# A change to a kernel

A Trainium2 kernel in raw Bass. Each change is traced through the code before it is run; then its result is given, and at the end why.

## The inputs

From the reference program:

~~~python
kernel_name = 'mk_seq_postln_d1_jaxref_r8_4b2c8f'
~~~

The reference program's inputs, by name, type and shape:

~~~text
L0_attn_hidden: float32 [4, 1024, 128]
L0_attn_norm1_w: float32 [128]
L0_attn_norm2_w: float32 [128]
L0_attn_g_wq: float32 [128, 128]
L0_attn_g_kv_down: float32 [128, 32]
L0_attn_g_k_up: float32 [32, 32]
L0_attn_g_v_up: float32 [32, 32]
L0_attn_g_wo: float32 [128, 128]
L0_attn_l_wq: float32 [128, 128]
L0_attn_l_wk: float32 [128, 32]
L0_attn_l_wv: float32 [128, 32]
L0_attn_l_wo: float32 [128, 128]
L0_ffn_sg_w: float32 [256, 128]
L0_ffn_su_w: float32 [256, 128]
L0_ffn_sd_w: float32 [128, 256]
L0_ffn_router_w: float32 [8, 128]
L0_ffn_routing_bias: float32 [8]
L0_ffn_wg: float32 [8, 256, 128]
L0_ffn_wu: float32 [8, 256, 128]
L0_ffn_wd: float32 [8, 128, 256]
~~~

## The kernel

This version passes the check below. Parts that the changes do not touch are left out, as marked.

~~~python
from contextlib import ExitStack
import concourse.bass as bass
from concourse import mybir
F32 = mybir.dt.float32
U32 = mybir.dt.uint32
F16 = mybir.dt.float16
ALU = mybir.AluOpType
ACT = mybir.ActivationFunctionType
AX = mybir.AxisListType
P = 128
D = 128
HEADS, GROUPS, HD = 16, 4, 8
REP = HEADS // GROUPS
B, S = 4, 1024
TPB = S // P
TILES = B * TPB
WINDOW = 32
CT = 4
CN = CT * P
CHUNKS = TILES // CT
QK = (HEADS + GROUPS) * HD
KV = GROUPS * HD
PROJ = QK + KV
VW = 32
EXPERTS, FF = 8, 256
UNITS = (1 + EXPERTS) * FF // P
WEIGHTS = 2 * FF + FF // P * D
EXPERT_LOADS, LOCAL_LOADS = 5, 5
RMS_EPS, LN_EPS = 1e-6, 1e-5
BANK = 512
# ... lines 31 to 33 left out
SLOT_COLS = 2 * BANK
RING_SLOTS, PROB_SLOTS = 2, 6
SIDES = 2
LAG, SHUT_LAG, BAND_LAG, MASK_AT = 2, 4, 4, 2
KEYS = 32
BLOCKS_OF_KEYS = S // KEYS
# ... lines 40 to 45 left out
LAST_LOCALS = 4
POST, LAST_POST = 3, 2
VALUE_BATCHES, QUERY_BATCHES = 3, 3
SHARES = 3
FINAL = SHARES - 1
SHARE_CHUNKS = (4, 2, 2)
SHARE_TILES = tuple(CT * n for n in SHARE_CHUNKS)
TILES_SO_FAR = tuple(sum(SHARE_TILES[:n + 1]) for n in range(SHARES))
SHARE_FIRST = (0,) + TILES_SO_FAR[:-1]
POSITIONS = 2 * TILES + EXPERTS
SHARE_ENDS = tuple(2 * tiles - EXPERTS for tiles in TILES_SO_FAR[:-1]) + (POSITIONS,)
SHARE_BEGINS = (0,) + SHARE_ENDS[:-1]
SHARE_POSITIONS = tuple(end - begin for begin, end in zip(SHARE_BEGINS, SHARE_ENDS))
# ... lines 59 to 61 left out
LISTS = tuple(EXPERTS * (2 if part else 1) for part in range(SHARES))
LATE = CHUNKS - 2
TO_ROW, FIRST_EXPERT, GAIN_AT, WEIGHT = range(D, D + 4)
ROW = D + 4
SCAN, ENDS = 8, 8
SHIFTS = tuple(tuple(2 ** n for n in range(6) if 2 ** n < tiles) for tiles in SHARE_TILES)
END_SHIFTS = tuple(tuple(2 ** n for n in range(6) if 2 ** n < entries) for entries in LISTS)
ROUTE = [(0, "route_add"), (1, "route_stats"), (2, "route_moments"), (4, "route_power"), (8, "route_token"), (10, "route_turn"), (12, "route_move"), (14, "route_logits"), (15, "route_bias")]
CHOOSE = [(17, "choose_exp"), (18, "choose", "prob"), (19, "choose", "first"), (20, "choose", "second"),
          (21, "choose", "third"), (22, "choose", "weights"), (23, "choose_rank"), (24, "choose", "totals"), (25, "choose", "scan"),
# ... lines 72 to 78 stand in the diff
                        (26, "choose", "weights"), (28, "choose_rank"), (34, "choose", "totals"), (34, "choose", "scan"),
                        (35, "choose", "slots"), (35, "choose", "slot1"), (36, "choose", "slot2")]
          + [(43 + i, "send", i) for i in range(SENT_INSIDE)]]
# ... lines 82 to 103 left out
SIDE_MOVES = {"turn_tokens": "move_tokens", "project": "rotate", "turn_values": "move_values", "turn_parts": "move_parts",
              "route_turn": "route_move", "route_logits": "route_bias", "choose_rank": "choose"}
# ... lines 106 to 108 left out
ROUTE_CONSTANTS_AT, ROUTE_MADE = 20, 11
CONSTANT_NAMES = ("rank", "numbers", "regions", "first_slots", "origins", "origins_twice", "multiples")
CONSTANT_SIZES = (EXPERTS, max(SHARE_POSITIONS), EXPERTS, EXPERTS, EXPERTS + 1, 2 * EXPERTS + 1, EXPERTS * (CAPACITY + 1))
# ... lines 112 to 117 stand in the diff
    def __call__(self, name, instruction, *operands):
        before = self.value(nth(self.steps, name) - 1)
        if not isinstance(before, int) or before:
# ... lines 121 to 124 left out
def choice_tiles(sb):
    most, positions, entries = max(SHARE_TILES), max(SHARE_POSITIONS), max(LISTS)
# ... lines 127 to 137 left out
def choose(dve, st, v, part, p_dve, ranked, stage):
    step = Steps(dve, P_DVE[part], p_dve, lambda n: n)
    tiles, positions, begin, entries = SHARE_TILES[part], SHARE_POSITIONS[part], SHARE_BEGINS[part], LISTS[part]
# ... lines 141 to 146 left out
    top1, first, top2, total, slot1, slot2 = (
# ... lines 148 to 256 left out
    order, step, local = [], 0, iter((1, b, qt) for b in range(B) for qt in range(TPB))
# ... lines 258 to 281 left out
def attention_layers(nc, st):
# ... lines 283 to 289 left out
    for n, (tile, kt, pair, step) in enumerate(order):
# ... lines 291 to 297 left out
    for when, _, _, tile, _ in weighed_in:
# ... lines 299 to 302 left out
    QTILES = len(tiles)
# ... lines 304 to 308 left out
    slot_step = [step for _, _, _, step in order]
# ... lines 310 to 315 left out
    N = len(slots)
# ... lines 317 to 321 left out
    weighing_of = {}
    for w, (q, kt, n) in enumerate(weighings):
        weighing_of[n] = w
# ... lines 325 to 327 left out
    project_at, added_step = {}, []
# ... lines 329 to 332 left out
    before = {}
    for q in sorted(range(QTILES), key=first_weighed.get):
        before[q] = next((p for p in sorted(range(QTILES), key=first_weighed.get, reverse=True)
                          if bank_of[p] == bank_of[q] and first_weighed[p] < first_weighed[q]), None)
# ... lines 337 to 340 left out
    def stages_beside(starts, route_starts=()):
        beside = {}
# ... lines 343 to 345 left out
        for chunk, start in zip(CHUNK_ORDER, starts):
# ... lines 347 to 351 left out
    def banks_of(starts, route_starts=()):
        bank_for, free_from, beside = {}, [min(starts)] * SIDES, stages_beside(starts, route_starts)
# ... lines 354 to 377 left out
    for chunk, start in zip(CHUNK_ORDER, starts):
        needed = min(slot_step[n] for n, (q, _, _) in enumerate(slots) if tiles[q][:2] == chunk[:2] and tiles[q][2] // CT == chunk[2])
        assert start + PREPARE_STEPS <= needed, (chunk, start, needed)
    route_starts = []
    for k, (_, b, c) in enumerate(ROUTED):
        start = max(ROUTE_AT[k], added_step[position[1, b, c * CT + CT - 1]] + 1)
        while banks_of(starts, route_starts + [start]) is None:
# ... lines 385 to 391 stand in the diff
    with ExitStack() as ctx:
        def sb(name, shape, dt=F32):
            return ctx.enter_context(nc.sbuf_tensor(name, shape, dt))
        def ps(name, shape, dt=F32):
            return ctx.enter_context(nc.psum_tensor(name, shape, dt))
        def sem(name):
            return ctx.enter_context(nc.semaphore(name))
        def two(name, shape, dt=F32):
            return [sb(f"{name}{p}", shape, dt) for p in range(2)]
        qs, ks, kd, va, vd = (st[k] for k in ("qs", "ks", "kd", "va", "vd"))
# ... lines 402 to 406 left out
        ps_s = ps("ps_s", [P, RING_SLOTS * SLOT_COLS])
        ps_v = [ps(f"ps_v{p}", [P, REP, P]) for p in range(2)]
# ... lines 409 to 411 left out
        def scores_at(n, at_col, width):
            first = n % RING_SLOTS * SLOT_COLS + at_col
            return ps_s[:, first:first + width]
        def probs_at(n, at_col, width):
            first = n % PROB_SLOTS * SLOT_COLS + at_col
            return prob[:, first:first + width]
# ... lines 418 to 432 left out
        sq, xn, xt = sb("sq", [P, CT, D]), sb("xn", [P, CT, D]), sb("xt", [P, CN])
        roped, tsin, sqh = (sb(n, [P, CT * QK]) for n in ("roped", "tsin", "sqh"))
        hs, hi, head_spare = (sb(n, [P, CT * QK // HD]) for n in ("hs", "hi", "head_spare"))
        v_rows, k_rows = sb("v_rows", [P, CT, KV]), sb("k_rows", [P, CN], F16)
# ... lines 437 to 443 stand in the diff
            sem(n) for n in ("sums_turned", "inverses", "heads_ready", "heads_turned", "y_ready", "added"))
        squared, summed, logged, inverted = (sem(n) for n in ("squared", "summed", "logged", "inverted"))
        xn_ready, xt_turned, xt_ready, projected, rope, roped_ready = (
            sem(n) for n in ("xn_ready", "xt_turned", "xt_ready", "projected", "rope", "roped_ready"))
        head_squared, head_logged, head_inverted, norm, split, paired, turned, parts_out = (
            sem(n) for n in ("head_squared", "head_logged", "head_inverted", "norm", "split", "paired",
                             "turned", "parts_out"))
        values_turned, values_out, keys_out = (sem(n) for n in ("values_turned", "values_out", "keys_out"))
        rows_cleared = sem("rows_cleared")
        r_loaded, r_dve, r_powered, r_turned, r_moved, r_logits, route_made = (
            sem(n) for n in ("r_loaded", "r_dve", "r_powered", "r_turned", "r_moved", "r_logits",
# ... lines 455 to 459 left out
        values_cleared, band_made, cleared = (sem(n) for n in ("values_cleared", "band_made", "cleared"))
        def after(engine, semaphore, value):
            if value > 0:
                engine.wait_ge(semaphore, value)
# ... lines 464 to 468 left out
            return TURNS * k + (TURNS - 1, 0, 1).index(j) + 1
        def route_value(k, name):
# ... lines 471 to 476 stand in the diff
            tiles = SHARE_TILES[part_of_chunk[chunk_number[chunk]]]
            return ps_p[bank_for[chunk, "choose_rank"]][:, 0:2 * tiles * EXPERTS].rearrange(
                "p (k t e) -> p k t e", k=2, e=EXPERTS)
        def batch_weighed(layer, b):
            return max(tile_weighed[position[layer, b, qt]] for qt in range(TPB))
# ... lines 482 to 488 left out
        def at_every_step(attend, stages):
            for s in STEPS_ALL:
                attend(s)
# ... lines 492 to 497 stand in the diff
            for b in range(1, B):
                of = slice(b * TPB, (b + 1) * TPB)
                sp.dma_start(x[:, of, :], st["hidden_tiles"][:, of, :]).then_inc(st["x_loaded"][b], 16)
            for name in ("weights", "w_router", "bias", "constants", "ids"):
# ... lines 502 to 516 left out
        def _(pool):
            newest, sent = [], [0] * FINAL
            def issued(semaphore, value):
                newest[:] = [(semaphore, value)]
            def square(chunk, k):
                layer, b, c = chunk
                if layer:
                    pool.wait_ge(added, position[0, b, c * CT + CT - 1] + 1)
# ... lines 525 to 530 left out
            def scale(chunk, k):
                pool.wait_ge(summed, SUM * (k + 1))
                after(pool, xt_turned, k)
                pool.tensor_tensor(xn[:], x[:, tiles_of(chunk), :], rstd[:].unsqueeze(2).to_broadcast([P, CT, D]),
                                   ALU.mult).then_inc(xn_ready, 1)
# ... lines 536 to 603 left out
            def shut_later(n):
                pool.wait_ge(exped, n + 1)
# ... lines 606 to 609 left out
            def make_route():
                pool.memset(half[:], -0.5).then_inc(route_made, 1)
                pool.memset(st["ones"][:], 1.0).then_inc(route_made, 1)
                pool.memset(st["earlier"][:], 1.0).then_inc(route_made, 1)
                for p in range(2):
                    pool.memset(choice["scan"][p][:], 0.0).then_inc(route_made, 1)
                    pool.memset(choice["ends"][p][:], 0.0).then_inc(route_made, 1)
                pool.wait_ge(st["experts_loaded"], 16 * EXPERT_LOADS)
                pool.memset(choice["taken"][:], 0.0).then_inc(route_made, 1)
                pool.tensor_copy(st["marked"][:, :, TO_ROW], st["ids"][:]).then_inc(route_made, 1)
                pool.tensor_copy(choice["base"][:], st["first_slots"]).then_inc(route_made, 1)
# ... lines 621 to 624 left out
            def route_power(chunk, k):
                pool.wait_ge(r_dve, route_value(k, "var_eps"))
                pool.tensor_tensor(r_rstd[:], r_rstd[:], half[:, 0:CT], ALU.pow).then_inc(r_powered, 1)
                issued(r_powered, k + 1)
            def send(chunk, k, i):
# ... lines 630 to 634 left out
                    pool.wait_ge(r_dve, route_value(k, TOKEN))
                t, n = SHARE_FIRST[part] + i // 2, i % 2
                pool.indirect_dma_start(
# ... lines 638 to 643 stand in the diff
                if s in CLEAR_VALUES_AT:
                    clear_values(CLEAR_VALUES_AT[s])
                if s == BAND_AT:
                    make_band()
                if s in CLEAR_BLOCKS_AT:
                    clear_blocks(CLEAR_BLOCKS_AT[s])
                if s == ROUTE_CONSTANTS_AT:
# ... lines 651 to 657 stand in the diff
                act.wait_ge(summed, SUM * k + 2)
                after(act, xn_ready, k)
                act.activation(rstd[:], mean[:], ACT.Ln).then_inc(logged, 1)
# ... lines 661 to 667 left out
            def attend(s):
# ... lines 669 to 672 left out
                if n >= PROB_SLOTS:
                    act.wait_ge(weighed, weighing_of[n - PROB_SLOTS] + 1)
                act.activation(probs_at(n, 0, SLOT_COLS), scores_at(n, 0, SLOT_COLS), ACT.Exp,
# ... lines 676 to 690 stand in the diff
                steps = [(dve.tensor_tensor, spare, value, value, ALU.mult),
                         (dve.tensor_tensor, spare, spare, of, ALU.mult),
                         (dve.tensor_scalar, spare, spare, -0.5 * gain, 1.5 * gain, ALU.mult, ALU.add),
                         (dve.tensor_tensor, value, value, spare, ALU.mult)]
# ... lines 695 to 698 left out
            def sum_squares(chunk, k):
# ... lines 700 to 702 left out
                dve.tensor_scalar(mean[:], mean[:], 1.0 / D, RMS_EPS, ALU.mult, ALU.add).then_inc(summed, 1)
# ... lines 704 to 713 left out
            def rotate(chunk, k, h):
# ... lines 715 to 720 left out
                half = pq.rearrange("p t (h i two) -> p t h i two", i=HD // 2, two=2)
# ... lines 722 to 725 left out
                dve.tensor_tensor(roped[:, cols].rearrange("p (t h d) -> p t h d", t=2, d=HD),
                                  pq.rearrange("p t (h d) -> p t h d", d=HD), cs, ALU.mult).then_inc(rope, 1)
# ... lines 728 to 868 left out
        def _(pe):
# ... lines 870 to 874 left out
            def turn_tokens(chunk, k):
                pe.wait_ge(xn_ready, k + 1)
                take_side(bank_for[chunk, "turn_tokens"], xt_ready, k + 1)
                for t in range(CT):
                    last = pe.transpose(side_tokens(chunk)[:, t * P:(t + 1) * P], xn[:, t, :], ident[:])
                last.then_inc(xt_turned, 1)
            def project_tokens(chunk, k, h):
# ... lines 882 to 885 left out
                for t in range(2):
                    at_col = (2 * h + t) * P
                    last = pe.matmul(side_projected(chunk, h)[:, t, 0:PROJ], xt[:, at_col:at_col + P],
                                     st["wall"][chunk[0]][:], start=True, stop=True)
                last.then_inc(projected, 1)
            def turn_values(chunk, k):
# ... lines 892 to 895 left out
                for b in range(4):
                    last = pe.matmul(side_values(chunk)[:, b], select[:, b].rearrange("p g n -> p (g n)"), v_rows[:],
                                     start=True, stop=True)
                last.then_inc(values_turned, 1)
            def turn_parts(chunk, k, j):
                pe.wait_ge(paired, PAIRINGS * (k + 1))
                take_side(bank_for[chunk, "turn_parts", j], parts_out, turn_value(k, j))
                if j == TURNS - 1:
                    for t in range(CT):
                        last = pe.transpose(side_keys(chunk)[:, t * P:(t + 1) * P],
                                            pairs[:, t, REP].rearrange("p g i d -> p (g i d)"), ident_half[:])
                else:
                    for t in range(2):
                        for r in range(REP):
                            last = pe.transpose(side_parts(chunk, j)[:, r, t * P:(t + 1) * P],
                                                pairs[:, 2 * j + t, r].rearrange("p g i d -> p (g i d)"), ident_half[:])
                last.then_inc(turned, 1)
            def route_turn(chunk, k):
                pe.wait_ge(r_dve, route_value(k, TOKEN))
                take_side(bank_for[chunk, "route_turn"], r_moved, k + 1)
                for t in range(CT):
                    last = pe.transpose(side_route(chunk)[:, t * P:(t + 1) * P], x[:, tiles_of(chunk).start + t, :], ident[:])
                last.then_inc(r_turned, 1)
            def route_logits(chunk, k):
                pe.wait_ge(r_moved, k + 1)
                if not k:
# ... lines 922 to 928 stand in the diff
                part = chosen_after[k]
                picks = choice["picks"][:, 0:SHARE_TILES[part], :]
                pe.wait_ge(p_dve[part], picked(part, "picks"))
                take_side(bank_for[chunk, "choose_rank"], p_dve[part], picked(part, "earlier"))
                pe.matmul(side_ranks(chunk)[:, 0], st["earlier"][:], picks, start=True, stop=True)
                pe.matmul(side_ranks(chunk)[:, 1], st["ones"][:], picks, start=True, stop=True).then_inc(p_ranked[part], 1)
            def score(n):
                q, kt, pair = slots[n]
                layer, b, qt = tiles[q]
                if qt % CT == 0 and (kt == qt and pair == 0 or kt is None):
                    chunk = (layer, b, qt // CT)
                    pe.wait_ge(parts_out, TURNS * (chunk_number[chunk] + 1))
# ... lines 941 to 946 stand in the diff
                        first = qt * P + at_query
                        last = pe.matmul(scores_at(n, at_col, REP * width).rearrange("p (r q) -> p r q", r=REP),
                                         kd[b % 2][:, kb, :], qs[b % QUERY_BATCHES][:, :, first:first + width], start=True,
                                         stop=True)
                    last.then_inc(scored, 1)
                    return
                for j in range(2):
                    g = 2 * pair + j
                    rows = slice(g * KEYS, (g + 1) * KEYS)
                    last = pe.matmul(scores_at(n, j * BANK, BANK).rearrange("p (r q) -> p r q", r=REP),
                                     ks[b % QUERY_BATCHES][rows, kt * P:(kt + 1) * P], qs[b % QUERY_BATCHES][rows, :, qt * P:(qt + 1) * P],
                                     start=True, stop=True)
                last.then_inc(scored, 1)
            def weigh(w):
# ... lines 961 to 967 left out
                else:
                    pe.wait_ge(exped, n + 2)
                if qt % CT == 0 and (kt == qt or layer):
                    chunk = (layer, b, qt // CT)
                    if layer:
# ... lines 973 to 978 stand in the diff
                    pe.wait_ge(added, before[q] + 1)
                if layer:
                    blocks = key_blocks(qt)
                    for m, (kb, at_query, width, at_col) in enumerate(blocks):
                        last = pe.matmul(bank[:, :, at_query:at_query + width], vd[b % 2][:, kb, :],
                                         probs_at(n, at_col, REP * width).rearrange("p (r q) -> p r q", r=REP),
                                         start=m == 0, stop=m == len(blocks) - 1)
                    last.then_inc(weighed, 1)
                    return
                for g in range(GROUPS):
                    last = pe.matmul(bank[g * VW:(g + 1) * VW, :, :], va[b % VALUE_BATCHES][:, kt, g, :],
                                     probs_at(n + g // 2, g % 2 * BANK, BANK).rearrange("p (r q) -> p r q", q=P),
                                     start=w == firsts[q], stop=w == lasts[q])
                last.then_inc(weighed, 1)
            def project_heads(q):
# ... lines 994 to 999 stand in the diff
                if s in project_at:
                    project_heads(project_at[s])
                for w in weigh_at.get(s, []):
# ... lines 1003 to 1016 stand in the diff
MARKED_AT = {ROUTED_AT[m] + 2: m // GROUP for m in range(0, PAIRS, GROUP)}
LATE_BEGIN, LATE_AT = 1, 4
PICK_AT = {1: {"blocks": 4, "ends": 4, "starts": 5, "past": 5, "rows": 6, "experts": 6},
# ... lines 1020 to 1030 stand in the diff
FINAL_SENDS = 6
RESULTS = 4
STEPS = range(0, len(SEQUENCE) + 7)
def expert_phase(nc, ins, out, st):
    x, ident, weights, choice = (st[k] for k in ("x", "ident", "weights", "choice"))
    index, table, x_rows, dispatched = (st[k] for k in ("index", "table", "x_rows", "dispatched"))
    late = slice(LATE * CT, CHUNKS * CT)
# ... lines 1038 to 1043 left out
    with ExitStack() as ctx:
        def sb(name, shape, dt=F32):
            return ctx.enter_context(nc.sbuf_tensor(name, shape, dt))
        def ps(name, shape, dt=F32):
            return ctx.enter_context(nc.psum_tensor(name, shape, dt))
        def sem(name):
            return ctx.enter_context(nc.semaphore(name))
# ... lines 1051 to 1053 left out
        acc = sb("acc", [P, TILES, D])
# ... lines 1055 to 1057 left out
        hidden = [sb(f"hidden{p}", [P, 2, FF]) for p in range(2)]
# ... lines 1059 to 1069 left out
        y_rows = nc.dram_tensor("y_rows", [2 * TILES * P + 2 * EXPERTS * P, D], F32).ap()
# ... lines 1071 to 1090 left out
        def after(engine, semaphore, value):
            if value > 0:
                engine.wait_ge(semaphore, value)
# ... lines 1094 to 1097 left out
        def chunk(c):
            return slice(c * CT, (c + 1) * CT)
# ... lines 1100 to 1118 left out
        def _(sp):
            sp.dma_start(x_in[:], st["hidden_tiles"][:, late, :]).then_inc(x_loaded, 16)
            def load_chosen(half):
                sp.wait_ge(y_sent[half], 16 * 2 * (PAIRS - EARLY_PAIRS if half else EARLY_PAIRS))
                for f in [f for f in GATHERED_AT if (f >= SHARE_CHUNKS[0]) == bool(half)]:
                    of = y_rows[2 * f * CN:2 * (f + 1) * CN, :].rearrange("(t p k) d -> p t k d", p=P, k=2)
# ... lines 1125 to 1141 left out
            for p in range(RESULTS):
                sp.wait_ge(out_stored[p], 16 * CHUNKS // RESULTS)
        @block.gpsimd
        def _(pool):
            def late_power():
                pool.wait_ge(l_dve, nth(LATE_STEPS, "var_eps"))
                pool.tensor_tensor(l_rstd[:], l_rstd[:], st["half"][:], ALU.pow).then_inc(l_powered, 1)
            def dispatch():
                pool.wait_ge(p_dve[FINAL], picked(FINAL, "index2"))
                pool.wait_ge(l_tokens, LATE_TILES)
                for t in range(SHARE_FIRST[FINAL], TILES):
                    for k in range(2):
                        pool.indirect_dma_start(
                            x_rows, bass.IndirectOffsetOnAxis(ap=index[:, t, k:k + 1], axis=0), st["marked"][:, t, :], None
                        ).then_inc(dispatched[FINAL], 16)
            def send_y(m):
                pool.wait_ge(y_out, ROUTED_AT[m] + 1)
                for t in range(2):
                    pool.indirect_dma_start(
                        y_rows, bass.IndirectOffsetOnAxis(ap=to_row[:, m, t:t + 1], axis=0), y[m][:, t, :], None
                    ).then_inc(y_sent[half_of(m)], 16)
            def power(f):
                pool.wait_ge(f_dve[f], nth(END, "var_eps"))
                pool.tensor_tensor(rstd[f][:], rstd[f][:], st["half"][:, 0:CT], ALU.pow).then_inc(f_rstd, 1)
            def dispatch_rest():
                for i in range(SENT_INSIDE, 2 * SHARE_TILES[1]):
# ... lines 1168 to 1170 left out
                    ).then_inc(dispatched[1], 16)
            dispatch_rest()
            late_power()
            for m in range(PAIRS):
                if m == FINAL_SENDS:
                    dispatch()
                send_y(m)
            for f in results:
                power(f)
        @block.scalar
        def _(act):
            def silu(n):
                act.wait_ge(gates, n + 1)
                after(act, hiddens, n - 1)
                act.activation(gated[n % 2][:], gate(n), ACT.Silu).then_inc(silus, 1)
            def move_rows(m):
                act.wait_ge(rows_turned, m + 1)
                after(act, gates, ROUTED_AT[m] - 1)
                act.activation(rows_t[m % 2][:], ps_x[:, 0:2, :], ACT.Copy).then_inc(rows_moved, 1)
            def move_tokens(c):
                act.wait_ge(tokens_turned, TURNED.index(c) + 1)
                act.activation(tokens_t[:, chunk(c), :], ps_x[:], ACT.Copy).then_inc(tokens_moved, 1)
            def move_hidden(n):
                act.wait_ge(h_turned, SEQUENCE[n][1] + 1)
                after(act, downs, n - 1)
                act.activation(hidden_t[n % 2][:], ps_h[:], ACT.Copy).then_inc(h_moved, 1)
# ... lines 1197 to 1208 left out
            def late_tokens():
                act.wait_ge(l_dve, nth(LATE_STEPS, "shift"))
                for t in range(LATE_TILES):
                    of = x[:, LATE * CT + t, :]
                    act.activation(of, of, ACT.Identity, bias=l_shift[:, t:t + 1], scale=l_rstd[:, t:t + 1]).then_inc(l_tokens, 1)
            for c in turned_at(-1):
                move_tokens(c)
            for step in STEPS:
# ... lines 1217 to 1222 left out
                if step == LATE_AT - 1:
                    late_tokens()
                for c in turned_at(step):
                    move_tokens(c)
                if step == LOGITS_AT + 1:
                    act.wait_ge(l_dve, nth(LATE_STEPS, "logit"))
                    act.activation(choice["logits"][FINAL][:], choice["logits"][FINAL][:], ACT.Exp, scale=-1.0).then_inc(p_exped[FINAL], 1)
                for f in [f for f, when in END_AT.items() if when + END_STEPS == step]:
                    normed(f)
                    store_result(f)
        @block.vector
        def _(dve):
            def late_step():
                return Steps(dve, LATE_STEPS, l_dve, lambda n: n)
            def end_step(f):
                return Steps(dve, END, f_dve[f], lambda n: n)
            def end_pair(f, pair):
# ... lines 1240 to 1244 left out
            def multiply(n):
# ... lines 1246 to 1252 left out
                dve.tensor_tensor(to, up(n), gated[n % 2][:], ALU.mult).then_inc(hiddens, 1)
            def move_y(n):
# ... lines 1255 to 1265 left out
                pair = slice(2 * m, 2 * m + 2)
                dve.tensor_tensor(acc[:, pair, :], base[:, pair, :], y_of(n), ALU.add).then_inc(y_out, 1)
# ... lines 1268 to 1270 left out
            def read_marks(g):
# ... lines 1272 to 1278 left out
                of = rows[:, g * GROUP % RING:g * GROUP % RING + GROUP, :, :]
                step("is_first", dve.tensor_tensor, is_first[:], of[:, :, :, FIRST_EXPERT],
                     choice["expert"][:, 2 * g * GROUP:2 * (g + 1) * GROUP].rearrange("p (m t) -> p m t", t=2), ALU.is_equal)
                step("to_row", dve.scalar_tensor_tensor, to_row[:, pairs, :], is_first[:], -1.0, of[:, :, :, TO_ROW], ALU.mult,
                     ALU.add)
                step("gain", dve.tensor_tensor, is_first[:], is_first[:], of[:, :, :, GAIN_AT], ALU.mult)
                step("weight", dve.tensor_tensor, of_weight[:, pairs, :], is_first[:], of[:, :, :, WEIGHT], ALU.add)
# ... lines 1286 to 1294 stand in the diff
                if n < len(SEQUENCE):
                    multiply(n)
                if n in MARKED_AT:
                    read_marks(MARKED_AT[n])
                if 0 <= n - LAST < len(SEQUENCE):
                    move_y(n - LAST)
# ... lines 1301 to 1316 left out
                for part, stage in [(part, stage) for part, at in PICK_AT.items() for stage, when in at.items() if when == n]:
# ... lines 1318 to 1321 left out
                    choose(dve, st, choice, part, p_dve[part], [ps_r[:, 1 + k] for k in range(2)], stage)
                for f in [f for f, when in GATHERED_AT.items() if when == n]:
                    combine(f, n)
                for f in [f for f, when in END_AT.items() if when == n]:
                    if f not in IN_TIME:
                        for pair in range(CT // 2):
                            end_pair(f, pair)
                    end_step(f)("var_eps", dve.tensor_scalar, rstd[f][:], moments[f][:, :, 1], LN_EPS, None, ALU.add)
                for f in [f for f, when in END_AT.items() if when + END_STEPS - 1 == n]:
                    dve.wait_ge(f_rstd, powers.index(f) + 1)
                    end_step(f)("shift", dve.scalar_tensor_tensor, shift[f][:], moments[f][:, :, 0], -1.0, rstd[f][:], ALU.mult,
                                ALU.mult)
        @block.tensor
        def _(pe):
# ... lines 1336 to 1340 left out
            def load_weights(m):
                if m in SHARE_PAIRS:
                    pe.wait_ge(p_dve[part_of(m)], picked(part_of(m), "table"))
                of = ahead[m // GROUP % 2]
# ... lines 1345 to 1347 left out
            def gate_up(n):
# ... lines 1349 to 1354 left out
                if kind == "routed":
                    for t, e in enumerate(weights_at[m]):
                        last = pe.matmul(ps_gu[n % 2][:, t, :], rows_t[m % 2][:, t, :], weights[:, bass.ds(e, 2 * FF)],
                                         start=True, stop=True)
                else:
                    for f in range(2 * FF // P):
                        last = pe.matmul(ps_gu[n % 2][:, f // 2, f % 2 * 2 * P:(f % 2 + 1) * 2 * P],
                                         weights[:, f * P:(f + 1) * P], tokens_t[:, 2 * m:2 * m + 2, :], start=True, stop=True)
                last.then_inc(gates, 1)
            def turn_hidden(n):
                pe.wait_ge(hiddens, n + 1)
                after(pe, h_moved, SEQUENCE[n][1])
                for t in range(2):
                    for f in range(2):
                        last = pe.transpose(ps_h[:, f, t, :], hidden[n % 2][:, t, f * P:(f + 1) * P], ident[:])
                last.then_inc(h_turned, 1)
            def turn_rows(m):
# ... lines 1372 to 1374 left out
                for t in range(2):
                    last = pe.transpose(ps_x[:, t, :], rows[:, m % RING, t, 0:D], ident[:])
                last.then_inc(rows_turned, 1)
            def turn_tokens(c):
                side_free()
                side_moved["tokens"] = (tokens_moved, TURNED.index(c) + 1)
                for t in range(CT):
                    last = pe.transpose(ps_x[:, t, :], x[:, c * CT + t, :], ident[:])
# ... lines 1383 to 1428 left out
def setup_phase(nc, ins, st):
    with ExitStack() as ctx:
# ... lines 1431 to 1433 left out
        loaded, latent_loaded, made, folded = (
            ctx.enter_context(nc.semaphore(n)) for n in ("loaded", "latent_loaded", "made", "folded"))
        block = ctx.enter_context(nc.Block())
        first = [
            (st["norm_w"][0][:], ins["norm1_w"].rearrange("(p a) -> p a", a=1)),
            (st["cos"][0][:], ins["cos_g"].rearrange("(t p) d -> p t d", p=P)),
            (st["sin"][0][:], ins["sin_g"].rearrange("(t p) d -> p t d", p=P)),
            (st["wall"][0][:, 0:D], ins["g_wq"]),
            (st["wo"][0][:], ins["g_wo"]),
# ... lines 1443 to 1482 left out
def program(nc, ins, out):
    with ExitStack() as ctx:
        def sb(name, shape, dt=F32):
            return ctx.enter_context(nc.sbuf_tensor(name, shape, dt))
        st = {
            "marked": sb("marked", [P, TILES, ROW]),
            "ident": sb("ident", [P, P]), "ident_half": sb("ident_half", [P, P], F16),
            "half_band": sb("half_band", [P, 2 * KEYS], F16),
            "band": sb("band", [P, SLOT_COLS], F16),
            "select": sb("select", [P, 4, GROUPS, KEYS]),
# ... lines 1493 to 1498 left out
        st.update(
            weights=sb("weights", [P, (1 + EXPERTS) * WEIGHTS]),
            constants=sb("constants", [P, CONSTANTS]),
            **{n: [ctx.enter_context(nc.semaphore(f"{n}{part}")) for part in range(SHARES)] for n in ("p_dve", "p_exped", "p_ranked")},
            expert_ins=ins, local_loaded=ctx.enter_context(nc.semaphore("local_loaded")), x_loaded=[ctx.enter_context(nc.semaphore(f"x_in_batch{b}")) for b in range(B)],
            choice=choice_tiles(sb), half=sb("half", [P, SHARE_TILES[FINAL]]),
# ... lines 1505 to 1507 left out
            x_rows=nc.dram_tensor("x_rows", [X_BLOCKS * P, ROW], F32).ap(),
            w_router=sb("w_router", [P, EXPERTS]), bias=sb("bias", [P, EXPERTS]),
            experts_loaded=ctx.enter_context(nc.semaphore("experts_loaded")),
            hidden_tiles=ins["hidden"].rearrange("b (t p) d -> p (b t) d", p=P))
# ... lines 1512 to 1515 left out
        st.update(rank=views["rank"], numbers=views["numbers"], regions=views["regions"], first_slots=views["first_slots"],
                  origins=[views["origins"], views["origins_twice"]],
                  multiples=views["multiples"].rearrange("p (e m) -> p e m", e=EXPERTS))
        with ExitStack() as both:
            st.update(
                qs=[both.enter_context(nc.sbuf_tensor(f"qs{b}", [P, REP, S], F16)) for b in range(QUERY_BATCHES)],
# ... lines 1522 to 1572 left out
~~~

## The check

Each version is built for the chip and then run in the instruction-level simulator with its race detector on. The run must end, and the outputs must be finite and agree with the reference within bounds. A version can fail by a data race, a semaphore race, a deadlock, NaN or inf, wrong values, a read of memory that it has not written, or a refusal by the build. The simulator fills memory that was never written with NaN and refuses most reads of bytes that still belong to an earlier tile. The race detector takes semaphore waits and drains, with what follows from them, as order. Queue order serves between TensorE's matmuls and transposes, except in the row-tile case below; on another engine it does not order a compute instruction's write after an earlier compute instruction's read, whatever the distance. It also counts as data races, when nothing orders them, two engines on one PSUM bank and 32-partition quadrant, reads included; two matmuls from different row tiles of one tiling mode into one bank and quadrant; and two Pool instructions in which different Q7 cores both read or both write the same 16 partitions, the cores being counted from each operand's start partition. A wait on an engine's compute instruction covers its earlier compute instructions. Most reads of SBUF or PSUM bytes last written under another tensor's name are refused, padding included.

## Change 1, to the kernel above

~~~diff
--- before.py
+++ after.py
@@ -72,7 +72,7 @@
           (26, "choose", "slots"), (27, "choose", "slot1"), (28, "choose", "slot2"), (29, "choose", "blocks"),
           (30, "choose", "ends"), (31, "choose", "starts"), (32, "choose", "past"), (33, "choose", "rows"),
           (34, "choose", "experts")]
-SENDS_FROM, SENT_INSIDE = 29, 10
+SENDS_FROM, SENT_INSIDE = 29, 7
 SEND = [(SENDS_FROM + i * 3 // 2, "send", i) for i in range(2 * SHARE_TILES[0])]
 INSIDE = [CHOOSE + SEND,
           CHOOSE[:1] + [(17, "choose", "prob"), (17, "choose", "first"), (20, "choose", "second"), (20, "choose", "third"),
@@ -112,6 +112,18 @@
 CONSTANTS = sum(CONSTANT_SIZES)
 CLEAR_ROWS_EVERY, ROWS_CLEARED = 8, EXPERTS + 1
 BAND_STEPS, CLEARS = 17, 2 + GROUPS
+FILLED = {0: (1, 0), 1: (1, 1), 3: (2, 0)}
+FILL_PAIRS = [c * CT // 2 + pair for c in FILLED for pair in range(CT // 2)]
+FILLS = len(FILL_PAIRS)
+FILL_BUFFERS = 4
+FILL = [(6, "fill_gate", 0), (7, "fill_gated", 0), (12, "fill_hidden", 0), (15, "fill_gate", 1), (16, "fill_gated", 1),
+        (18, "fill_gate", 2), (19, "fill_gate", 3), (19, "fill_hidden", 1), (20, "fill_down", 0), (21, "fill_down", 1),
+        (22, "fill_gated", 2), (23, "fill_gated", 3), (23, "fill_moved", 0), (23, "fill_moved", 1), (24, "fill_gate", 4),
+        (25, "fill_gated", 4), (26, "fill_hidden", 2), (27, "fill_hidden", 3), (32, "fill_gate", 5), (33, "fill_gated", 5),
+        (33, "fill_hidden", 4), (34, "fill_hidden", 5), (36, "fill_added", 0), (37, "fill_added", 1)]
+FILL_END = [(1, "fill_down", 2), (1, "fill_down", 3), (1, "fill_moved", 2), (1, "fill_moved", 3), (2, "fill_down", 4),
+            (2, "fill_down", 5), (2, "fill_moved", 4), (2, "fill_moved", 5), (8, "fill_added", 2), (8, "fill_added", 3),
+            (8, "fill_added", 4), (8, "fill_added", 5)]
 class Steps:
     def __init__(self, engine, steps, semaphore, value):
         self.engine, self.steps, self.semaphore, self.value = engine, steps, semaphore, value
@@ -385,7 +397,11 @@
             start += 1
         route_starts.append(start)
     beside, bank_for = stages_beside(starts, route_starts), banks_of(starts, route_starts)
-    STEPS_ALL = range(min(beside), max(max(beside), added_step[-1]) + 1)
+    fills = {}
+    for first, entries in ((starts[-1], FILL), (slot_step[N - LAST_LOCALS], FILL_END)):
+        for when, *stage in entries:
+            fills.setdefault(first + when, []).append(stage)
+    STEPS_ALL = range(min(beside), max(max(beside), max(fills), added_step[-1]) + 1)
     ROPE = ["cosine", "sine_even", "sine_odd", "values"]
     NORM = ["head_sum", "head_mean", "head_square", "head_product", "head_factor", "head_scale", "normed"]
     SUM, SPLITS, PAIRINGS = 6, PARTS, 3
@@ -437,7 +453,12 @@
         pairs = sb("pairs", [P, CT, TURNED, GROUPS, QUARTERS, HD], F16)
         r_in, r_tokens = (sb(n, [P, CT, D]) for n in ("r_in", "r_tokens"))
         r_stats, r_moments, r_rstd = sb("r_stats", [P, CT, 6]), sb("r_moments", [P, CT, 2]), sb("r_rstd", [P, CT])
-        choice, half = st["choice"], st["half"]
+        choice, half, weights = st["choice"], st["half"], st["weights"]
+        fill_gated_to = [vd[0][:, 4 * n:4 * n + 4, :].rearrange("p m d -> p (m d)") for n in range(FILL_BUFFERS)]
+        fill_up_to = [vd[0][:, 4 * n:4 * n + 4, :].rearrange("p m d -> p (m d)") for n in range(FILL_BUFFERS, 2 * FILL_BUFFERS)]
+        fill_hidden_to = [kd[0][:, 8 * n:8 * n + 8, :].rearrange("p m d -> p (m d)").bitcast(F32) for n in range(FILL_BUFFERS)]
+        fill_gates, fill_silus, fill_ups, fill_hiddens, fill_downs, fill_moves, fill_adds = (
+            sem(n) for n in ("fill_gates", "fill_silus", "fill_ups", "fill_hiddens", "fill_downs", "fill_moves", "fill_adds"))
         by_head = pairs[:].rearrange("p t s g i d -> p (t s g) i d")
         scored, exped, shut, banded, weighed = (sem(n) for n in ("scored", "exped", "shut", "banded", "weighed"))
         sums_turned, inverses, heads_ready, heads_turned, y_ready, added = (
@@ -471,6 +492,22 @@
             return k * len(R_STEPS) + nth(R_STEPS, name)
         def side_route(chunk):
             return ps_p[bank_for[chunk, "route_turn"]][:]
+        def routed_tokens(k):
+            if k not in FILLED:
+                return r_tokens[:]
+            b, half_of = FILLED[k]
+            return va[b][:, half_of * CT:(half_of + 1) * CT].rearrange("p t g m -> p t (g m)")
+        def fill_scores(n):
+            return ps_s[:, n % RING_SLOTS * SLOT_COLS:(n % RING_SLOTS + 1) * SLOT_COLS]
+        def fill_tokens(n):
+            first = FILL_PAIRS[n] * 2 % CT
+            return routed_tokens(FILL_PAIRS[n] * 2 // CT)[:, first:first + 2, :]
+        def fill_sums(n):
+            return ps_v[n % 2][:, 0:2, :]
+        def fill_y(n):
+            return probs_at(N - 6 + n // 4, n % 4 * 2 * D, 2 * D).rearrange("p (t d) -> p t d", d=D)
+        def fill_x(n):
+            return x[:, 2 * FILL_PAIRS[n]:2 * FILL_PAIRS[n] + 2, :]
         def side_logits(chunk):
             return ps_p[bank_for[chunk, "route_logits"]][:, 0:CT * EXPERTS].rearrange("p (t e) -> p t e", e=EXPERTS)
         def side_ranks(chunk):
@@ -492,6 +529,9 @@
                 for chunk, name, *where in beside.get(s, []):
                     if name in stages:
                         stages[name](chunk, chunk_number[chunk], *where)
+                for name, n in fills.get(s, []):
+                    if name in stages:
+                        stages[name](n)
         block = ctx.enter_context(nc.Block(no_gpsimd_drain=True))
         @block.sync
         def _(sp):
@@ -638,6 +678,21 @@
                     st["x_rows"], bass.IndirectOffsetOnAxis(ap=st["index"][:, t, n:n + 1], axis=0), st["marked"][:, t, :], None
                 ).then_inc(st["dispatched"][part], 16)
                 sent[part] = 16 * (i + 1)
+            def fill_hidden(n):
+                pool.wait_ge(fill_silus, n + 1)
+                pool.wait_ge(fill_ups, n + 1)
+                after(pool, fill_downs, n - FILL_BUFFERS + 1)
+                if not n:
+                    pool.wait_ge(weighed, batch_weighed(1, 2))
+                pool.tensor_tensor(fill_hidden_to[n % FILL_BUFFERS], fill_up_to[n % FILL_BUFFERS], fill_gated_to[n % FILL_BUFFERS],
+                                   ALU.mult).then_inc(fill_hiddens, 1)
+                issued(fill_hiddens, n + 1)
+            def fill_added(n):
+                pool.wait_ge(fill_moves, n + 1)
+                if not n:
+                    pool.wait_ge(st["dispatched"][0], 16 * 2 * SHARE_TILES[0])
+                pool.tensor_tensor(fill_x(n), fill_x(n), fill_y(n), ALU.add).then_inc(fill_adds, 1)
+                issued(fill_adds, n + 1)
             def attend(s):
                 if s in shut_at:
                     shut_later(shut_at[s])
@@ -651,7 +706,9 @@
                     make_route()
             at_every_step(attend, {"square": square, "scale": scale, "add": add, "square_heads": square_heads,
                                            "pair_parts": pair_parts, "spread_keys": spread_keys,
-                                   "route_power": route_power, "send": send})
+                                   "route_power": route_power, "send": send, "fill_hidden": fill_hidden,
+                                   "fill_added": fill_added})
+            pool.wait_ge(fill_adds, FILLS)
         @block.scalar
         def _(act):
             def invert(chunk, k):
@@ -676,15 +733,31 @@
                                scale=HD ** -0.5 / GAIN ** 2).then_inc(exped, 1)
             def route_move(chunk, k):
                 act.wait_ge(r_turned, k + 1)
-                after(act, r_logits, k)
-                act.activation(r_tokens[:].rearrange("p t d -> p (t d)"), side_route(chunk), ACT.Copy).then_inc(r_moved, 1)
+                if k in FILLED:
+                    act.wait_ge(weighed, batch_weighed(0, FILLED[k][0]))
+                else:
+                    after(act, r_logits, k)
+                act.activation(routed_tokens(k).rearrange("p t d -> p (t d)"), side_route(chunk), ACT.Copy).then_inc(r_moved, 1)
             def choose_exp(chunk, k):
                 logits = choice["logits"][chosen_after[k]]
                 act.wait_ge(r_dve, route_value(k, "logit"))
                 act.activation(logits[:], logits[:], ACT.Exp, scale=-1.0).then_inc(p_exped[chosen_after[k]], 1)
+            def fill_gated(n):
+                act.wait_ge(fill_gates, n + 1)
+                if not n:
+                    act.wait_ge(weighed, batch_weighed(1, 2))
+                after(act, fill_hiddens, n - FILL_BUFFERS + 1)
+                of = fill_scores(n)
+                act.activation(fill_gated_to[n % FILL_BUFFERS], of[:, 0:BANK], ACT.Silu).then_inc(fill_silus, 1)
+                act.activation(fill_up_to[n % FILL_BUFFERS], of[:, BANK:], ACT.Copy).then_inc(fill_ups, 1)
+            def fill_moved(n):
+                act.wait_ge(fill_downs, n + 1)
+                if not n:
+                    act.wait_ge(weighed, weighing_of[N - LAST_LOCALS - 1] + 1)
+                act.activation(fill_y(n), fill_sums(n), ACT.Copy).then_inc(fill_moves, 1)
             nc.scalar.preload_act_table_set("natural_log_exp_and_others")
             at_every_step(attend, {"invert": invert, "invert_heads": invert_heads, "route_move": route_move,
-                                   "choose_exp": choose_exp})
+                                   "choose_exp": choose_exp, "fill_gated": fill_gated, "fill_moved": fill_moved})
         @block.vector
         def _(dve):
             def refine(value, of, spare, semaphore, done, gain=1.0):
@@ -922,7 +995,7 @@
                     pe.wait_ge(st["experts_loaded"], 16 * EXPERT_LOADS)
                 take_side(bank_for[chunk, "route_logits"], r_dve, route_value(k, "logit"))
                 for t in range(CT):
-                    last = pe.matmul(side_logits(chunk)[:, t, :], r_tokens[:, t, :], st["w_router"][:], start=True, stop=True)
+                    last = pe.matmul(side_logits(chunk)[:, t, :], routed_tokens(k)[:, t, :], st["w_router"][:], start=True, stop=True)
                 last.then_inc(r_logits, 1)
             def choose_rank(chunk, k):
                 pe.wait_ge(route_made, ROUTE_MADE)
@@ -941,6 +1014,8 @@
                     if layer:
                         pe.wait_ge(keys_out, GROUPS * (local_number[chunk] + 1))
                 after(pe, exped, n - RING_SLOTS + 1)
+                if n == N - LAST_LOCALS:
+                    pe.wait_ge(fill_ups, FILLS)
                 if layer:
                     blocks = key_blocks(qt)
                     for m, (kb, at_query, width, at_col) in enumerate(blocks):
@@ -973,6 +1048,8 @@
                         pe.wait_ge(values_out, GROUPS * (local_number[chunk] + 1))
                     else:
                         pe.wait_ge(rope, rope_value(chunk_number[chunk], 1, "values"))
+                if q == QTILES - LAST_LOCALS:
+                    pe.wait_ge(fill_moves, FILLS)
                 if w == firsts[q] and bank_of[q] >= 2:
                     take_side(bank_of[q] - 2, added, q + 1)
                 elif w == firsts[q] and before[q] is not None:
@@ -994,6 +1071,26 @@
                 pe.wait_ge(heads_turned, q + 1)
                 pe.matmul(sums_bank(q)[:, 1, :], ot[q % 2][:], st["wo"][tiles[q][0]][:], start=True, stop=True
                           ).then_inc(y_ready, 1)
+            def fill_gate(n):
+                if not n:
+                    pe.wait_ge(exped, N - LAST_LOCALS)
+                after(pe, fill_ups, n - RING_SLOTS + 1)
+                for f in range(2 * FF // P):
+                    last = pe.matmul(fill_scores(n)[:, f * 2 * P:(f + 1) * 2 * P], weights[:, f * P:(f + 1) * P], fill_tokens(n),
+                                     start=True, stop=True)
+                last.then_inc(fill_gates, 1)
+            def fill_down(n):
+                pe.wait_ge(fill_hiddens, n + 1)
+                if not n:
+                    pe.wait_ge(added, QTILES - LAST_LOCALS)
+                after(pe, fill_moves, n - 1)
+                hidden = fill_hidden_to[n % FILL_BUFFERS].rearrange("p (f t n) -> p f t n", f=2, t=2)
+                for t in range(2):
+                    for f in range(2):
+                        at_col = 2 * FF + f * D
+                        last = pe.matmul(fill_sums(n)[:, t, :], hidden[:, f, t, :], weights[:, at_col:at_col + D], start=f == 0,
+                                         stop=f == 1)
+                last.then_inc(fill_downs, 1)
             def attend(s):
                 if s in score_at:
                     score(score_at[s])
@@ -1003,14 +1100,14 @@
                     weigh(w)
             at_every_step(attend, {"turn_tokens": turn_tokens, "project": project_tokens, "turn_values": turn_values,
                                    "turn_parts": turn_parts, "route_turn": route_turn, "route_logits": route_logits,
-                                   "choose_rank": choose_rank})
+                                   "choose_rank": choose_rank, "fill_gate": fill_gate, "fill_down": fill_down})
 PAIRS = POSITIONS // 2
 SHARE_PAIRS = tuple(end // 2 for end in SHARE_ENDS)
 EARLY_PAIRS = -(-EARLY_POSITIONS // 2)
 RING = 8
 GROUP = 4
 SHARED_FIRST = [8, 9, 10, 11]
-SHARED_LAST = [j for j in range(TILES // 2) if j not in SHARED_FIRST]
+SHARED_LAST = [j for j in range(TILES // 2) if j not in SHARED_FIRST + FILL_PAIRS]
 SEQUENCE = ([("shared", j) for j in SHARED_FIRST] + [("routed", m) for m in range(PAIRS)] + [("shared", j) for j in SHARED_LAST])
 ROUTED_AT = {m: n for n, (kind, m) in enumerate(SEQUENCE) if kind == "routed"}
 SHARED_AT = {j: n for n, (kind, j) in enumerate(SEQUENCE) if kind == "shared"}
@@ -1020,11 +1117,11 @@
            2: {"prob": 8, "first": 8, "second": 9, "third": 9, "weights": 9, "totals": 11, "scan": 11, "slots": 11, "slot1": 12,
                "slot2": 12, "blocks": 13, "ends": 13, "starts": 14, "past": 14, "rows": 15, "experts": 15}}
 TURN_AT = {c: SHARED_AT[c * CT // 2] - 3 if c * CT // 2 in SHARED_LAST else SHARED_FIRST.index(c * CT // 2) // 2 - 1
-           for c in range(LATE)} | {c: LATE_AT + c - LATE for c in range(LATE, CHUNKS)}
+           for c in range(LATE) if c not in FILLED} | {c: LATE_AT + c - LATE for c in range(LATE, CHUNKS)}
 LOGITS_AT = LATE_AT + 2
-GATHERED_AT = {0: 34, 1: 36, 2: 37, 3: 38, 6: 46, 4: 47, 7: 48, 5: 49}
+GATHERED_AT = {0: 34, 1: 36, 3: 38, 2: 40, 6: 45, 4: 46, 7: 47, 5: 48}
 LAST = 2
-IN_TIME = [f for f, when in GATHERED_AT.items() if when <= SHARED_AT[2 * f] + LAST]
+IN_TIME = [f for f, when in GATHERED_AT.items() if f not in FILLED and when <= SHARED_AT[2 * f] + LAST]
 END_AT = {f: SHARED_AT[2 * f + 1] + LAST if f in IN_TIME else when + 1 for f, when in GATHERED_AT.items()}
 END_STEPS = 2
 FINALS_AFTER = PAIRS - 1
@@ -1286,9 +1383,9 @@
             def combine(f, n):
                 step = end_step(f)
                 dve.wait_ge(chosen[f], 16)
-                if f not in IN_TIME:
+                if f not in IN_TIME and f not in FILLED:
                     dve.wait_ge(y_out, SHARED_AT[2 * f + 1] + 1)
-                step("first", dve.tensor_tensor, acc[:, chunk(f), :], (x if f in IN_TIME else acc)[:, chunk(f), :],
+                step("first", dve.tensor_tensor, acc[:, chunk(f), :], (x if f in IN_TIME or f in FILLED else acc)[:, chunk(f), :],
                      chosen_y[f][:, :, 0, :], ALU.add)
                 step("second", dve.tensor_tensor, acc[:, chunk(f), :], acc[:, chunk(f), :], chosen_y[f][:, :, 1, :], ALU.add)
             for n in STEPS:
~~~

### Trace

1. The hunks in order.
   - SENT_INSIDE 10→7 changes how many part-1 sends run inside the attention phase.
   - FILLED, FILL_PAIRS, FILLS, FILL and FILL_END are new tables.
   - `fills` extends STEPS_ALL.
   - Buffers over vd[0] and kd[0] are added, with seven semaphores.
   - `routed_tokens` places routed tokens in va[1] and va[2]; fill_scores uses ps_s, fill_sums uses ps_v, fill_y uses prob, fill_x uses x.
   - The step loop runs fills after attend and beside.
   - Pool gains fill_hidden, fill_added and a closing wait. ACT gains fill_gated, fill_moved and a new route_move guard.
   - PE gains fill_gate, fill_down and waits in score and weigh.
   - The expert phase drops six shared pairs, and TURN_AT, GATHERED_AT, IN_TIME and combine change.

2. Constants. FILLED has keys 0, 1, 3, so FILL_PAIRS = [0,1,2,3,6,7] and FILLS = 6. FILL has gates 0..5, gated 0..5, hidden 0..5, down 0..1, moved 0..1 and added 0..1. FILL_END has down, moved and added 2..5. Every n appears once for each stage. TILES = 32, so there are 16 shared pairs; SHARED_FIRST is 8..11 and SHARED_LAST becomes [4,5,12,13,14,15], ten in all.

3. SEQUENCE. POSITIONS = 64+8 = 72, PAIRS = 36, so the length is 4+36+6 = 46 and STEPS runs to 52. SHARED_AT: 4→40, 5→41, 12→42, 13→43, 14→44, 15→45. GATHERED_AT: chunk 2 at 40, 6 at 45, 4 at 46, 7 at 47, 5 at 48. IN_TIME needs when ≤ SHARED_AT[2f]+2. For f=2: 40 ≤ 42, yes. f=6: 45 ≤ 44, no. f=7: 47 ≤ 46, no. f=4: SHARED_AT[8]=0, no. f=5, no. The test `f not in FILLED and` comes first, so SHARED_AT[0] is never looked up. END_AT: 0→35, 1→37, 3→39, 2→43, 6→46, 4→47, 7→48, 5→49. The last plus END_STEPS is 51, inside STEPS.

4. Does the in-expert order hold for the non-IN_TIME chunks? combine(6) at 45 waits y_out ≥ SHARED_AT[13]+1 = 44. move_y(n-2) at step 45 covers entry 43, which is issued earlier in the same step, so the wait is met. combine(7) at 47 needs 46, and entry 45 moves at 47. That closes. For chunk 2, combine at step 40 writes acc from x, and move_y of entries 40 and 41 runs at 42 and 43; `base` is left out but follows IN_TIME. END_AT[2] = SHARED_AT[5]+2 = 43, the step of the last move, as the formula intends.

5. Does TURN_AT lose an entry it needs? Chunks below LATE = 6 outside FILLED are 2, 4 and 5. Chunk 2: SHARED_AT[4]−3 = 37. Chunks 4 and 5: index(8)//2−1 = −1 and index(10)//2−1 = 0. Chunks 6 and 7: 4 and 5. No dropped pair needs tokens_t, because `gate_up` for shared pairs reads tokens_t only for pairs in SEQUENCE. Closed.

6. Semaphore counts. fill_gates, silus, ups, hiddens, downs, moves and adds each rise by one per n on a single engine. fill_gate(n) waits ups ≥ n−1, the right release for a two-slot ring. fill_gated(4) waits hiddens ≥ 1, and fill_hidden(4) waits downs ≥ 1. fill_down(n) waits moves ≥ n−1, which frees bank n%2.

7. Is there a deadlock across the step tables? In-order queues are walked with starts[-1] = s0.
   - PE: gate0 (6), gate1 (15), gate2 (18) needing ups ≥ 1, gate3 (19) needing ups ≥ 2, down0 (20), down1 (21), gate4 (24) needing ups 3, gate5 (32) needing ups 4.
   - ACT: gated0 (7), gated1 (16), gated2 (22), gated3 (23), moved0 and moved1 (23), gated4 (25) needing hiddens ≥ 1, gated5 (33) needing hiddens ≥ 2.
   - Pool: hidden0 (12), hidden1 (19), hidden2 and hidden3 (26, 27), hidden4 (33) needing downs ≥ 1, hidden5 (34) needing downs ≥ 2.
   
   Each wait points to an earlier table entry.

8. The gates on entry. fill_gate(0) waits exped ≥ N−4, so all scores but the last four are already consumed. score(N−4) waits fill_ups ≥ 6, and gate5 must precede it on PE. gate5 sits at s0+32 and score(N−4) at slot_step[N−LAST_LOCALS]. score_at versus slot_step is not printed in full, but attend runs before the fills in a step, so slot_step[N−4] must exceed s0+32. The last chunk of CHUNK_ORDER is prepared for the final slots: the assertion `start + PREPARE_STEPS <= needed` and the use of slot_step[N−4] as the start of FILL_END fit one layout, in which the last four locals wait for the last chunk. Are FILL steps 36 and 37 then consistent? They are Pool's fill_added 0 and 1, needing only moves, and the part-0 dispatch. That poses no order problem.

9. Does weigh(last four) wait moves ≥ 6 after the downs? `if q == QTILES - LAST_LOCALS: pe.wait_ge(fill_moves, FILLS)` precedes the write to a ps_v bank. Downs 4 and 5 are at slot_step[N−4]+2. With LAG = 2 or BAND_LAG = 4 the local weighing comes later: a local's weigh is at or after +4 if BAND_LAG applies; with +2, attend would come before fill_down(4), which would hang. The weigh_at table is left out; "exped n+2"/SHUT_LAG and BAND_LAG = 4 suggest locals lag 4, the layer branch waiting on banded probabilities. fill_down(0) waits added ≥ QTILES−4, so ps_v is drained there. The tail's added(QTILES−5) must be done by s0+20; its project steps are unseen.

10. Bank conflicts. fill_gate writes slot n%2 of ps_s, two banks, a 512-column matmul split in two 256-column matmuls per bank, each closed start and stop. ACT reads after fill_gates. The score at N−4 waits all ups. fill_sums uses ps_v[n%2][:, 0:2, :], 256 fp32 in one 2 KiB bank. For t=0 then t=1 the groups are sequential and closed, so the second `start` clearing bits, as the Trainium skill's PSUM page states, does no harm.

11. Are the aliases ordered? vd[0] is used for b%2 = 0; batch_weighed(1,2) covers its last reader, batch 2. kd[0] is read by scores of batch 2, earlier than those weighings, so it is covered. Batch 3 uses kd[1] and vd[1]. The writers of vd[0] and kd[0], clear_blocks, move_values and key spreading, precede those readers. All match. The Silu output, hidden = up × gated, is column-consistent: f = 0,1 gate in bank 0, up in bank 1.

12. Does ACT's fill_gated change of dtype matter? If vd is F16, precision falls slightly; the matmul mixes only fp32 hidden with fp32 weights. Legal.

13. routed_tokens. va[b] at [P, TPB, GROUPS, VW]: 4 tiles × 128 columns match D. Chunks 0 and 1 use va[1], 3 uses va[2]. VALUE_BATCHES = 3 means va[0] serves batches 0 and 3, va[1] batch 1 and va[2] batch 2 of layer 0. route_move waits batch_weighed(0, b). The columns unused by va are rewritten whole. `prob` takes F16 scores in weigh, and va pairs with it as an operand. If va is F16, a matmul of fp32 weights against F16 tokens mixes dtypes. The printed code's fill_y also uses probs as fp32-agnostic copy, while kd is explicitly `.bitcast(F32)` and vd and va are not. As the author bitcasts kd only, va and vd are evidently F32 or the author's matmul would mix; their dtype declaration is left out.

14. The r_tokens release. route_move for k not in FILLED waits r_logits ≥ k, as before. k indexes ROUTED; fill_tokens indexes by chunk c = pair·2//4, equal to k only if ROUTED order begins 0,1,·,3 in chunk order. SHARE_FIRST and `send` use t in chunk order, which supports this.

15. fill_added writes x pairs 0..3, 6 and 7. Readers of x: route_turn and route_add earlier; `marked` holds dispatch data. Pool's in-place add waits fill_moves, which follow those reads by logits → gates. Does fill_gate wait for tokens? gate n reads va, written by route_move; PE waited r_moved ≥ k+1 in route_logits, and by s0 chunk 3's route must be issued. gate0 comes after N−4 exps. Experts' weights are loaded by the k=0 experts_loaded wait, but shared weights sit in `weights`; EXPERT_LOADS includes "weights" in the printed list. Closed.

16. fill_y: probs_at(N−6 + n//4, ...). Slots N−6 and N−5 are prior slots; the last four use N−4..N−1, distinct among six PROB_SLOTS. fill_moved(0) waits weighed through N−5, covering N−6. fill_y holds 256 columns × 4 = 1024 per slot. prob in F16 would round the shared output to about 5e-4 relative, an error small beside typical bounds. Pool's added reads after moves. The last `pool.wait_ge(fill_adds, FILLS)` covers the block end; no PSUM is touched by Pool.

17. Forecast. The riskiest access is the last locals' reuse of ps_v under `pe.wait_ge(fill_moves, FILLS)`, which hangs only if their weighing precedes FILL_END step 2; the lag table is unseen, and BAND_LAG points to a later step. The aliases, counts and expert tables close on printed lines. No failure is established, so a pass is forecast with some weight on a hang or a race.

Verdict before the run: it passes the check (chance of passing: 66 in 100).

### Result

The version deadlocked.

~~~text
DeadlockException: Deadlock detected!
simulate(): machine quiescent with 9 timeline(s) still parked — deadlock:
  Core 0: PL waits for DVE, DVE waits for PL.
  Core 0: PL is stuck at I-8124 (RegisterMove, just before kernel.py:1257): y_out (Sem198) is 35 and must be >= 36. DVE I-9160 (TensorTensor, kernel.py:1356) would add 1, but comes 5 instructions after I-9153, where DVE is stuck; 10 more instructions would add to it.
  Core 0: DVE is stuck at I-9153 (EventSemaphore, just before kernel.py:134): f_rstd (Sem215) is 0 and must be >= 1. PL I-8158 (TensorTensor, kernel.py:1262) would add 1, but comes 20 instructions after I-8124, where PL is stuck; 7 more instructions would add to it.
  Core 0: SP is stuck at I-7816 (DMACopy, kernel.py:1222): y_sent1 (Sem187) is 224 and must be >= 384. PL I-8125 (DMACopy, kernel.py:1257) would add 16, but comes 1 instruction after I-8124, where PL is stuck; 9 more instructions would add to it.
  Core 0: PE is stuck at I-11400 (EventSemaphore, just before kernel.py:1466): hiddens (Sem194) is 37 and must be >= 38. DVE I-9157 (TensorTensor, kernel.py:1350) would add 1, but comes 3 instructions after I-9153, where DVE is stuck; 8 more instructions would add to it.
  Core 0: ACT is stuck at I-8513 (Activation, kernel.py:1304): f_dve0 (Sem207) is 11 and must be >= 12. DVE I-9154 (TensorScalarPtr, 
~~~

## Trying a fix

DVE needs `f_rstd` at least 1, which Pool's `power(f)` adds. Pool runs its `results` loop only after every `send_y(m)` and is held with `y_out` 35 of 36, in `send_y(31)`. Dropping pairs 0 and 1 from `SHARED_LAST` takes chunk 0 out of `IN_TIME`; `END_AT[0]` becomes 34+1 = 35. DVE waits for the power at step 36, after moving entry 34, while the last send needs entry 39, moved at step 41. Chunks 1 and 3, ending at 37 and 39, repeat the slip. SP, PE and the cut ACT line follow. The `FILLED` ends must start at 40 or later. Moving the powers between sends would also do; `END_AT` keeps Pool's order, which the left-out `powers` likely shares.

~~~diff
--- before.py
+++ after.py
@@ -1123,5 +1123,6 @@
 LAST = 2
 IN_TIME = [f for f, when in GATHERED_AT.items() if f not in FILLED and when <= SHARED_AT[2 * f] + LAST]
-END_AT = {f: SHARED_AT[2 * f + 1] + LAST if f in IN_TIME else when + 1 for f, when in GATHERED_AT.items()}
+END_AT = {f: SHARED_AT[2 * f + 1] + LAST if f in IN_TIME else ROUTED_AT[PAIRS - 1] + 1 + list(FILLED).index(f) if f in FILLED
+          else when + 1 for f, when in GATHERED_AT.items()}
 END_STEPS = 2
 FINALS_AFTER = PAIRS - 1
~~~

The ends become 40, 41, 42, 43, 46, 47, 48 and 49, in the old order. At step 41 `move_y` raises `y_out` to 40 before DVE asks for `f_rstd`, so Pool can finish its sends and reach `power(0)`, whose input was made at step 40. No count changes, and the last store step stays 51. Left-out users of `END_AT`, and a race or wrong value that the deadlock hid, remain the risk. Chance of passing: 76 in 100.

The patched version passed the check.

The pass confirms that ending the `FILLED` chunks at 40, 41 and 42 breaks the cycle; the patched version was not run on a chip. It cures the fault and gives up only the end steps 35, 37 and 39. One correction: `f not in FILLED` itself takes chunk 0 out of `IN_TIME`. The bound 40 holds only for Pool's present order, and the orders of `results` and `powers` were guessed, since their definitions are left out.

## Why change 1 failed

A wait in an in-order queue can be met only if neither its producer nor anything queued ahead of that producer needs what the waiting queue issues later. Here the rule comes from the code's waits. Before the change chunk 0 was in `IN_TIME`, so its shift stood at step 44, after the last routed move. The Trainium skill's page on debugging hangs lists unsatisfiable semaphore waits as a cause, so a chip would hang too (not run).

The trace in hindsight. Step 3 computed "0→35, 1→37, 3→39" and then asked only whether the last value was "inside STEPS". Step 4 compared y_out with `combine` and ignored its Pool reader, `send_y`. Step 7 searched for cycles in the attention tables alone. Nobody paired the Vector wait on f_rstd with the printed Pool order, so step 17's claim that the "expert tables close on printed lines" is false. Step 17 also counts the aliases as closed, although step 13 says that the dtype declaration of va and vd is left out.

Steps 9 and 17 named a different hang, at `pe.wait_ge(fill_moves, FILLS)`. The message shows the listed queues in the expert phase, so that wait was met; the patched version keeps the line. Step 9's suggestion that local weighing lags by `BAND_LAG` was a guess from a constant's name, and step 13's conclusion on dtypes inferred a declaration from a bitcast instead of a line. Step 13 also says that `prob` takes F16 scores, which is false: the scores stand in `ps_s`, which has the default dtype F32, and the declaration of `prob` is left out.

To carry over. When a change moves a wait earlier in one queue, or its producer later in another, find where the producer stands in its own queue. Compare the semaphore value needed by the producer and by every wait ahead of it with the value that the waiting queue has reached before its wait; where a third queue raises the semaphore, follow that queue's waits in the same way.
